# A change to a kernel

A Trainium2 kernel in raw Bass. Each change is traced through the code before it is run; then its result is given, and at the end why.

## The inputs

The reference program's inputs, by name, type and shape:

~~~text
x: float32 [2, 2048, 512]
ctx_1024: float32 [2, 128, 512]
L0_xattn_Wq: float32 [512, 512]
L0_xattn_bq: float32 [512]
L0_xattn_Wk: float32 [512, 512]
L0_xattn_bk: float32 [512]
L0_xattn_Wv: float32 [512, 512]
L0_xattn_bv: float32 [512]
L0_xattn_Wo: float32 [512, 512]
L0_xattn_bo: float32 [512]
L0_ffn_router_w: float32 [16, 512]
L0_ffn_correction_bias: float32 [16]
L0_ffn_gate_w: float32 [16, 512, 128]
L0_ffn_up_w: float32 [16, 512, 128]
L0_ffn_down_w: float32 [16, 128, 512]
L0_ffn_shared_gate_w: float32 [1024, 512]
L0_ffn_shared_up_w: float32 [1024, 512]
L0_ffn_shared_down_w: float32 [512, 1024]
~~~

## The kernel

This version passes the check below. Parts that the changes do not touch are left out, as marked.

~~~python
from contextlib import ExitStack
import numpy as np
import concourse.bass as bass
from concourse import mybir
F32 = mybir.dt.float32
F16 = mybir.dt.float16
ALU = mybir.AluOpType
ACT = mybir.ActivationFunctionType
AX_X = mybir.AxisListType.X
P = 128
B, L, D = 2, 2048, 512
M = 128
TOP_K = int(2 * np.log(L))
E, H = 16, 128
GROUPS, PER_GROUP, TOP_GROUPS, TOP_E = 4, 4, 2, 4
HS = 1024
SH = HS // H
KC = D // P
S = B * L
T = S // P
TB = 4
NB = S // (P * TB)
BLK = P * TB
NA = L // P
PTW = M + L + M
EARLY = L - BLK
EPS = 1e-5
WS = 64.0
NP = S * TOP_E
BLOCKS = (NP + E * (P - 1)) // P + 1
WITH = NB // 2 - 1
FIRST = WITH + 2
SPLIT = E // (FIRST - WITH)
OLD = 2 * TB
OLD_LAST = FIRST * TB - (NB - FIRST - 1) * OLD
TURNS = OLD + TB
RING = 4
ROWS_RING = 6
ID_MID = S / 2.0
ROUND = 12582912.0
GONE = -3.0e38
C_ID, C_ONES, C_J0, C_J1, C_IS, C_T = 0, 128, 132, 260, 388, 516
C_END = C_T + NA * P
R_EXP, R_BLK, R_TRI = 0, E, E + BLOCKS
R_END = R_TRI + P
# ... lines 46 to 52 left out
    scale = 1.0 / (4 * D)
# ... lines 54 to 66 left out
    def __init__(self, engine, semaphore):
        self.engine, self.semaphore, self.count = engine, semaphore, 0
    def start(self, instruction):
        self.count += 1
        instruction.then_inc(self.semaphore, 1)
    def wait(self):
        self.engine.wait_ge(self.semaphore, self.count)
    def done(self, instruction):
        self.start(instruction)
        self.wait()
def build(nc, x, ctxT, wk, wqT, wv, wo, biases, bo, cb, routerT, gu_w, dn_w, const, const_r, out):
    with ExitStack() as ctx:
        def sem(name):
            return ctx.enter_context(nc.semaphore(name))
        KB = 1024
        R1, R2, R3 = 48 * KB, 96 * KB, 65280
        arena = ctx.enter_context(nc.sbuf_tensor("arena", [P, (R1 + R2 + R3) // 4], F32))
        def view(offset, shape, dt=F32):
            n = int(np.prod(shape))
            v = arena[:, offset // 4:(offset + n * (2 if dt == F16 else 4)) // 4]
            if dt != F32:
                v = v.bitcast(dt)
            if len(shape) == 2:
                v = v.rearrange("p (a b) -> p a b", a=shape[0])
            elif len(shape) == 3:
                v = v.rearrange("p (a b c) -> p a b c", a=shape[0], b=shape[1])
            return v
# ... lines 94 to 105 left out
        dn_hi_r, dn_lo_r = view(o + 64 * KB, [E, D], F16), view(o + 80 * KB, [E, D], F16)
        o1 = R1 + R2
        c_sb = view(o1, [C_END])
        vo = view(o1 + 10368, [B, D])
        st = [view(o1 + 14464, [BLK]), view(o1 + 16512, [BLK])]
        s_silu, s_h = view(o1, [BLK]), view(o1 + 2 * KB, [BLK])
        s_hb = view(o1 + 4 * KB, [2, 2, BLK], F16)
        scores = view(o1 + 8 * KB, [T * E])
        xtb_p = arena[:, (o1 + 10368) // 4:(o1 + 10368 + 32 * KB) // 4].bitcast(F16).rearrange(
            "p (j r) -> p j r", j=2)[:, :, 0:2 * KC * BLK].rearrange("p j (n q) -> p j n q", n=2 * KC)
        o2 = o1 + 18560
        pt = [view(o2, [PTW]), view(o2 + PTW * 4, [PTW])]
        hi16 = [view(o2, [TB, D], F16), view(o2 + 32 * KB, [TB, D], F16)]
        lo16 = [view(o2 + 4 * KB, [TB, D], F16), view(o + 76 * KB, [TB, D], F16)]
        biased, tmp, cnt, slot = (view(o2 + 2 * KB * i, [T * E]) for i in range(4))
        xg = view(o2, [4, 2 * D], F16)
        router_rows = view(o2 + 8 * KB, [2 * KC, BLK], F16)
        x1b = view(o2 + 16 * KB, [TB, D])
        row, taken = [view(o2, [L]), view(o2 + 16 * KB, [L])], [view(0, [L]), view(o + 64 * KB, [L])]
        bo_sb = view(o2 + 20 * KB, [D])
        o3 = o2 + 24 * KB
        xn = view(o3, [TB, D])
        g_sb = view(o3 + 8 * KB, [KC, B * M])
        stage = [view(o + 64 * KB, [3 * D]), view(o + 70 * KB, [3 * D])]
        stage_r = [view(o3, [3 * D]), view(o3 + 6 * KB, [3 * D])]
        top8 = view(o + 89 * KB, [T, 8])
        top8_at = view(o + 90 * KB, [T, 8], mybir.dt.uint32)
        top8_e = view(o + 91 * KB, [T, 8])
        picked = [view(o + 92 * KB + KB * i, [T * E], F16) for i in range(TOP_E)]
        hot_row = [view(o2 + KB * i, [TOP_E, P], F16) for i in range(4)]
        hot_blk = [view(o2 + 4 * KB + 2 * BLOCKS * TOP_E * i, [TOP_E, BLOCKS], F16) for i in range(3)]
        hot_blk.append(view(o1 + 8 * KB, [TOP_E, BLOCKS], F16))
        xgT = view(o3, [2, 2 * KC, P], F16)
        xgT_odd = view(o1, [2, 2 * KC, P], F16)
        y_sb = view(o3 + 4 * KB, [2, D])
        r_silu, r_h = view(o3 + 8 * KB, [2, H]), view(o3 + 9 * KB, [2, H])
        r_hb, r_hT = view(o3 + 10 * KB, [2, 2, H], F16), view(o3 + 11 * KB, [2, 2, P], F16)
        ybuf = [view(o + 8 * KB * r, [TOP_E, D]) for r in range(RING)]
        x1c = view(o + 8 * KB * RING, [RING, D])
        o4 = o3 + 12 * KB
        small = view(o4, [(R1 + R2 + R3 - o4) // 4])
        at = [0]
        def little(n, dt=F32):
            words = n if dt != F16 else (n + 1) // 2
            v = small[:, at[0]:at[0] + words]
            at[0] += words
            assert at[0] <= (R1 + R2 + R3 - o4) // 4
            return v if dt == F32 else v.bitcast(dt)
        I32 = mybir.dt.int32
        blocks_e = little(BLOCKS + 8, I32)
        chosen_after = little((T + 1) * E, F16)
        chosen = chosen_after[:, E:]
        bias_sb = little(3 * KC)
        bqk = little(B)
        id16 = little(P, F16)
        early = little(2 * TB * E)
# ... lines 162 to 188 left out
        bank = [ctx.enter_context(nc.psum_tensor(f"bank{i}", [P, 512], F32)) for i in range(8)]
        bank16 = [bk[:, :].bitcast(F16) for bk in bank]
        pt_dram = nc.dram_tensor("pt_dram", [B, P, PTW], F32)
        mean_dram = nc.dram_tensor("mean_dram", [B, L], F32)
        g_dram = nc.dram_tensor("g_dram", [B, M + L], F32)
        xr_dram = nc.dram_tensor("xr_dram", [S, 2 * D], F16)
        x1_dram = nc.dram_tensor("x1_dram", [S, D], F32)
        x1s_dram = nc.dram_tensor("x1s_dram", [S, D], F32)
        y_dram = nc.dram_tensor("y_dram", [BLOCKS * P, D], F32)
# ... lines 198 to 204 left out
        y_tiles = y_dram.rearrange("(n p) d -> n p d", p=P)
        def only(v, i, *rest):
            v = v[(slice(None), bass.ds(i, 1)) + rest]
            names = "abcd"[:len(v.shape) - 1]
            if len(v.shape) == 3:
                return v.rearrange("p a b -> p (a b)")
            return v.rearrange("p a b c -> p (a b) c")
        def item(d, i):
            d = d[bass.ds(i, 1)]
            if len(d.shape) == 3:
                return d.rearrange("a p n -> (a p) n")
            return d.rearrange("a p t n -> (a p) t n")
        def skewed(b, start, pitch, first, end):
            return bass.AP(pt_dram, b * P * PTW + start + first, [[pitch, P], [1, end - first]])
        s_const, s_tables, s_kw2 = sem("identity_in"), sem("tables_in"), sem("wk_in_2")
# ... lines 220 to 247 left out
        s_whi, s_wlo = sem("shared_w_hi"), sem("shared_w_lo")
        s_wrd_r = sem("routed_w_read")
        s_whi_r, s_wlo_r = sem("routed_w_hi"), sem("routed_w_lo")
        s_rt = sem("router_split")
        s_sig, s_chosen, s_rank = sem("scores_ready"), sem("chosen_ready"), sem("ranks_done")
        s_expert = sem("block_experts_ready")
        s_hot, s_hot_used, s_tok = sem("one_hot_ready"), sem("one_hot_used"), sem("tokens_ready")
        s_token_now, s_row_now = sem("tokens_copied"), sem("rows_copied")
        s_ids = sem("token_ids_ready")
        s_dve = sem("dve_step")
        s_xt, s_x1i = sem("xt_in"), sem("x1_in")
        s_sg, s_su, s_ss, s_sh32 = sem("shared_gate"), sem("shared_up"), sem("shared_silu"), sem("shared_h32")
        s_shh, s_shl, s_sd = sem("shared_h_hi"), sem("shared_h_lo"), sem("shared_down")
        s_x1s, s_x1sw = sem("x1s_ready"), sem("x1s_written")
        s_xg = [sem(f"rows_gathered{r}") for r in range(4)]
        s_tx, s_txe = sem("even_rows_turned"), sem("even_rows_turned_saved")
        s_odd = [sem(f"odd_rows_turned{h}") for h in range(2)]
        s_rg, s_rs, s_rh = sem("routed_gate_up"), sem("routed_silu"), sem("routed_h32")
        s_rhh, s_rhl = sem("routed_h_hi"), sem("routed_h_lo")
        s_ht, s_hte, s_rd = sem("routed_h_turned"), sem("routed_h_turned_saved"), sem("routed_down")
        s_ye = sem("y_saved")
        s_yw = [sem("y_written0"), sem("y_written1")]
        s_yg = [sem(f"y_gathered{r}") for r in range(RING)]
        s_x1c = [sem(f"x1s_in{r}") for r in range(RING)]
        s_cmb = sem("result_added")
        s_out = [sem(f"out_written{r}") for r in range(RING)]
        s_out_blk = sem("out_block_written")
        block = ctx.enter_context(nc.Block())
        PARTS = ((0, 0), (0, 1), (1, 0))
        def settled(engine):
            engine.wait_ge(s_const, 16)
        @block.sync
        def _(sp):
            sp.dma_start(ctx_sb, ctxT).then_inc(s_kw, 16)
            sp.dma_start(wk_sb[:, 0:KC // 2, :], wk[:, 0:KC // 2, :]).then_inc(s_kw, 16)
            sp.dma_start(bias_sb, biases).then_inc(s_kw, 16)
            sp.dma_start(wk_sb[:, KC // 2:KC, :], wk[:, KC // 2:KC, :]).then_inc(s_kw2, 16)
            for q in range(NB):
                sp.dma_start(x_sb[:, TB * q:TB * q + TB, :], x_rows[q]).then_inc(s_x[q], 16)
                if q == 0:
                    sp.dma_start(wq_sb, wqT).then_inc(s_qw, 16)
                    sp.dma_start(c_sb[:, 0:C_J0], const[:, 0:C_J0]).then_inc(s_const, 16)
                if q == 1:
# ... lines 291 to 297 left out
            def skew_early(b):
                sp.wait_ge(s_pt_sb, 4 * b + 3)
                sp.dma_start(pt_dram[b][:, M:M + EARLY], pt[b][:, M:M + EARLY]).then_inc(s_ptw[b], 16)
                sp.wait_ge(s_ptw[b], 16)
                if b:
                    sp.wait_ge(s_u, b)
                sp.dma_start(skew_c[:, 0:EARLY - M], skewed(b, 2 * M - 1, PTW - 1, 0, EARLY - M)).then_inc(s_sk[b], 16)
                sp.dma_start(skew_d[:, M:EARLY], skewed(b, 1, PTW + 1, M, EARLY)).then_inc(s_sk[b], 16)
            def skew_late(b):
                sp.wait_ge(s_pt_sb, 4 * (b + 1))
                sp.dma_start(pt_dram[b][:, M + EARLY:PTW], pt[b][:, M + EARLY:PTW]).then_inc(s_ptw[b], 16)
                sp.dma_start(pt_dram[b][:, 0:M], pt[b][:, 0:M]).then_inc(s_ptw[b], 16)
                sp.wait_ge(s_ptw[b], 48)
                sp.dma_start(skew_c[:, EARLY - M:L], skewed(b, 2 * M - 1, PTW - 1, EARLY - M, L)).then_inc(s_sk2[b], 16)
                sp.dma_start(skew_d[:, EARLY:L], skewed(b, 1, PTW + 1, EARLY, L)).then_inc(s_sk2[b], 16)
                sp.dma_start(skew_d[:, 0:M], skewed(b, 1, PTW + 1, 0, M)).then_inc(s_sk2[b], 16)
            def means(b):
                sp.wait_ge(s_mT_sb, b + 1)
                sp.dma_start(mean_dram[b].rearrange("(a p) -> a p", p=P), meanT[0:NA, :]).then_inc(s_mw[b], 16)
                sp.wait_ge(s_mw[b], 16)
                sp.dma_start(row[b][0:1, :], mean_dram[b:b + 1, :]).then_inc(s_row[b], 16)
            def delays(b):
                sp.wait_ge(s_g, b + 1)
                sp.dma_start(g_dram[b:b + 1, M:M + L], row[b][0:1, :]).then_inc(s_gw, 16)
                sp.dma_start(g_dram[b:b + 1, 0:M], row[b][0:1, L - M:L]).then_inc(s_gw, 16)
                sp.wait_ge(s_gw, 32 * (b + 1))
            def circulant(k, j):
                sp.dma_start(st[j], bass.AP(g_dram, (k // (NB // B)) * (M + L) + k % (NB // B) * BLK + 1, [[1, P], [1, BLK]])
                             ).then_inc(s_st[j], 16)
            def x1_out(k):
                sp.wait_ge(s_x1, TB * (k + 1))
                sp.dma_start(x1_rows[k], x_sb[:, k * TB:k * TB + TB, :]).then_inc(s_x1w, 16)
            def second_norm_out(k, j):
                sp.wait_ge(s_hi, k + 1)
                sp.dma_start(xr_rows[k][:, :, 0:D], hi16[j]).then_inc(s_xrw[j], 16)
                sp.wait_ge(s_lo, k + 1)
                sp.dma_start(xr_rows[k][:, :, D:2 * D], lo16[j]).then_inc(s_xrw[j], 16)
            def next_circulant(k, j):
                sp.wait_ge(s_at, TB * (k + 1))
                circulant(k + 2, j)
            def turned(k, dst):
                sp.wait_ge(s_xrw[k % 2], 32 * (k // 2 + 1))
                return sp.dma_start_transpose(dst, xr_dram[k * BLK:(k + 1) * BLK, :])
            def for_router(k):
                sp.wait_ge(s_lg, k)
                turned(k, router_rows).then_inc(s_tp2, 16)
            def turned_in(k, dst):
                sp.wait_ge(s_xt, 16 * k)
                turned(k, dst).then_inc(s_xt, 16)
            def x1_in(k):
                sp.dma_start(x1b, x1_rows[k]).then_inc(s_x1i, 16)
            def x1s_out(k):
                sp.wait_ge(s_x1s, TB * (k + 1))
                sp.dma_start(x1s_rows[k], x1b).then_inc(s_x1sw, 16)
            def routed_weights(n, j):
                if not isinstance(n, int) or n >= 2:
                    sp.wait_ge(s_wlo_r, n - 1)
                sp.dma_start(stage_r[j][:, 0:2 * D], item3(gu_w, SH + n)).then_inc(s_stage_r[j], 16)
                sp.dma_start(stage_r[j][:, 2 * D:3 * D], item3(dn_w, SH + n)).then_inc(s_stage_r[j], 16)
            def item3(d, i):
                return d[bass.ds(i, 1)].rearrange("a p n -> (a p) n")
# ... lines 359 to 410 left out
            def later_turned_in(k):
                turned_in(k + 2, xtb_p[:, (k - WITH) % 2, :, :])
            def next_x1_in(k):
                sp.wait_ge(s_x1sw, 16 * (k + 1))
                x1_in(k + 1)
# ... lines 416 to 423 left out
            def turn_odd(h, gathered, used):
                settled(sp)
                sp.wait_ge(s_xg[2 * h + 1], gathered)
                if used is not None:
                    sp.wait_ge(s_rg, used)
                sp.dma_start_transpose(xgT_odd[:, h, :, :], xg[:, 2 * h + 1, :]).then_inc(s_odd[h], 16)
            def four_blocks(i):
                loop = not isinstance(i, int)
                gathered = sp.to_reg(16 * i + 16) if loop else 16 * i + 16
                for h in range(2):
                    used = 4 * i + (2 * h - 2)
                    turn_odd(h, gathered, sp.to_reg(used) if loop else used)
            sp.wait_ge(s_shl, FIRST * SH)
            for h in range(2):
                turn_odd(h, 16, None)
            four_blocks(1)
            x1s_out(FIRST - 1)
            four_blocks(2)
            later_turned_in(FIRST - 1)
            four_blocks(3)
            next_x1_in(FIRST - 1)
            with sp.Fori(4, BLOCKS // 4) as i:
                four_blocks(i)
            def take(o, j):
                if not isinstance(o, int) or o >= RING:
                    sp.wait_ge(s_out[j], 16 * (o // RING))
                sp.dma_start(x1c[:, j, :], item(x1s_tiles, o)).then_inc(s_x1c[j], 16)
            def results_out(k, old, last):
                for p in range(old):
                    o = (k - FIRST) * OLD + p
                    sp.wait_ge(s_cmb, TOP_E * ((k - FIRST) * TURNS + p + 1))
                    sp.dma_start(item(out_tiles, o), x1c[:, p % RING, :]).then_inc(s_out[p % RING], 16)
                    if not last or p < old - RING:
                        take(o + RING, p % RING)
                sp.wait_ge(s_x1s, TB * (k + 1))
                sp.dma_start(item(out_rows, k), x1b).then_inc(s_out_blk, 16)
            sp.wait_ge(s_rd, BLOCKS)
            for j in range(2):
                sp.wait_ge(s_yw[j], 16 * BLOCKS // 2)
            sp.wait_ge(s_x1sw, 16 * FIRST)
            for o in range(RING):
                take(o, o)
            for k in range(FIRST, NB):
                results_out(k, OLD_LAST if k == NB - 1 else OLD, k == NB - 1)
                if k + 2 < NB:
                    turned_in(k + 2, xtb_p[:, (k - WITH) % 2, :, :])
                sp.wait_ge(s_out_blk, 16 * (k - FIRST + 1))
                if k + 1 < NB:
                    sp.dma_start(x1b, x1_rows[k + 1]).then_inc(s_x1i, 16)
            for r in range(RING):
                sp.wait_ge(s_out[r], 16 * (FIRST * TB // RING))
        @block.tensor
        def _(pe):
            mm, turn = nc.tensor.matmul, nc.tensor.transpose
            def project(dst, lhs, rhs):
                for k in range(KC):
                    last = mm(dst, lhs(k), rhs(k), start=(k == 0), stop=(k == KC - 1))
                last.then_inc(s_mm, 1)
            def turn_first(q):
                for t in range(TB):
                    pe.wait_ge(s_xn, q * TB + t + 1)
                    if q:
                        pe.wait_ge(s_tp_sb, (q - 1) * TB + t + 1)
                    for k in range(KC):
                        last = turn(bank[t][:, k * P:k * P + P], xn[:, t, k * P:k * P + P], c_sb[:, C_ID:C_ID + P])
                    last.then_inc(s_tp, 1)
            def correlate(q):
                pe.wait_ge(s_tp_sb, q * TB + TB)
                if q >= 2:
                    pe.wait_ge(s_pt_sb, q - 1)
                b = q // 4
                for k in range(KC):
                    last = mm(bank[4 + q % 2][:, :], g_sb[:, k, b * M:b * M + M], xnT[q % 2][:, k, :],
                              start=(k == 0), stop=(k == KC - 1))
                last.then_inc(s_pt, 1)
# ... lines 499 to 522 left out
            def skewed_sums(b, tiles):
                for a in tiles:
                    mm(bank[6][:, 2 * a:2 * a + 2], skew_c[:, a * P:a * P + P], c_sb[:, C_ONES:C_ONES + 2],
                       start=True, stop=False)
                    last = mm(bank[6][:, 2 * a:2 * a + 2], skew_d[:, a * P:a * P + P],
                              c_sb[:, C_ONES + 2:C_ONES + 4], start=False, stop=True)
                return last
            def sums_early(b):
                pe.wait_ge(s_sk[b], 32)
                if b:
                    pe.wait_ge(s_u_sb, 3 * b)
                skewed_sums(b, range(1, EARLY // P - 1))
            def sums_late(b):
                pe.wait_ge(s_sk2[b], 48)
                skewed_sums(b, [0, *range(EARLY // P - 1, NA)]).then_inc(s_u, 1)
            def even_parts(b):
                pe.wait_ge(s_u_sb, 3 * (b + 1))
                pe.wait_ge(s_tables, 16)
                if b:
                    pe.wait_ge(s_mT_sb, b)
                e = bank[7][:, 0:2 * NA].rearrange("p (v a) -> p v a", v=2)
                mm(e, c_sb[:, C_ID:C_ID + P], sums, start=True, stop=False)
                mm(e, c_sb[:, C_J0:C_J0 + P], mirrored[:, :, 0:NA], start=False, stop=False)
                mm(e, c_sb[:, C_J1:C_J1 + P], mirrored[:, :, 1:NA + 1], start=False, stop=True).then_inc(s_ev, 1)
            def mean_correlation(b):
                pe.wait_ge(s_ev_sb, 3 * (b + 1))
                m = bank[7][0:NA, 64:64 + P]
                mm(m, even_s, c_sb[:, C_IS:C_IS + P], start=True, stop=False)
                for a in range(NA):
                    last = mm(m, even_w[:, NA - a:2 * NA - a], c_sb[:, C_T + a * P:C_T + a * P + P],
                              start=False, stop=(a == NA - 1))
                last.then_inc(s_mT, 1)
# ... lines 555 to 576 left out
            def attention(n, j, banks):
                pe.wait_ge(s_st[j], 16 * ((n >> 1) + 1))
                for t in range(TB):
                    if t == 2 and banks[t] == 6:
                        pe.wait_ge(s_lgs, n)
                    elif t >= 2 and banks[t] == t - 2:
                        pe.wait_ge(s_x1, t - 1)
                    mm(bank[banks[t]][:, :], st[j][:, t * P:t * P + P], only(vo, n // (NB // B)), start=True, stop=True
                       ).then_inc(s_at, 1)
            def logits(n, rows):
                for t in range(TB):
                    for m, (xv, wp, c) in enumerate((xv, wp, c) for xv, wp in PARTS for c in range(KC)):
                        last = mm(bank[6][:, t * E:t * E + E], rows[:, xv * KC + c, t * P:t * P + P],
                                  (rt_hi, rt_lo)[wp][:, c, :], start=(m == 0), stop=(m == 3 * KC - 1))
                last.then_inc(s_lg, 1)
            def shared_gate_up(k, xt, c, read):
                for g, s_done in ((0, s_sg), (1, s_su)):
                    if read:
                        pe.wait_ge(*read[g])
                    n = 0
                    for xv, wp in PARTS:
                        for kc in range(KC):
                            w = only((gu_hi_s, gu_lo_s)[wp], c, slice(kc * 2 * H + g * H, kc * 2 * H + g * H + H))
                            last = mm(bank[g][:, :], w, xt(xv * KC + kc), start=(n == 0), stop=(n == 3 * KC - 1))
                            n += 1
                    last.then_inc(s_done, 1)
            def used(k, c):
                return (s_ss, k * SH + c), (s_sh32, k * SH + c)
            def added(n):
                return (s_x1, n * TB + 1), (s_x1, n * TB + 2)
            def shared_down(k, c, half, first, final):
                pe.wait_ge(s_shl, k * SH + c + 1)
                for t in range(TB):
                    for n, (hv, wp) in enumerate(PARTS):
                        last = mm(bank[2 + t][:, :], s_hb[:, half, hv, t * P:t * P + P], only((dn_hi_s, dn_lo_s)[wp], c),
                                  start=(first and n == 0), stop=(final and n == 2))
                last.then_inc(s_sd, 1)
# ... lines 614 to 646 left out
            def places():
                pe.wait_ge(s_chosen, 1)
                mm(bank[6][:, :], tri16, chosen, start=True, stop=False)
                for t in range(T - 1, 1, -1):
                    mm(bank[6][:, t * E:T * E], ones16, chosen[:, 0:(T - t) * E], start=False, stop=False,
                       skip_group_check=True)
                mm(bank[6][:, :], ones16, chosen_after[:, 0:T * E], start=False, stop=True)
                for t in range(T):
                    last = mm(bank[7][:, 0:E], ones16, chosen[:, t * E:t * E + E], start=(t == 0), stop=(t == T - 1))
                last.then_inc(s_rank, 1)
            def shared_with_places():
                k, xt = WITH, lambda n: xtb_p[:, 0, n, :]
                pe.wait_ge(s_xt, 16 * (k + 1))
                for c in range(SH):
                    shared_gate_up(k, xt, c, used(k, c))
                    if c == 1:
                        pe.wait_ge(s_x1s, k * TB)
                    if c:
                        shared_down(k, c - 1, (c - 1) % 2, c == 1, False)
                    if c == 3:
                        places()
                shared_down(k, SH - 1, 1, False, True)
            def shared(k, after=None):
                xt = lambda n: only(xtb_p, (k - WITH) % 2, n)
                pe.wait_ge(s_xt, 16 * (k + 1))
# ... lines 672 to 687 left out
            def tokens(c):
                for q in range(4):
                    pe.wait_ge(s_hot, 4 * c + q + 1)
                    for i in range(TOP_E):
                        last = mm(bank[6][:, 0:BLOCKS], hot_row[q][:, i, :], hot_blk[q][:, i, :],
                                  start=(isinstance(c, int) and c == q == i == 0),
                                  stop=(isinstance(c, int) and c == SH - 1 and q == 3 and i == TOP_E - 1))
                    last.then_inc(s_hot_used, 1)
# ... lines 696 to 702 left out
            def experts(at):
                return nc.values_load_multi_w_load_instructions(
                    blocks_e[0:1, bass.ds(at, 8)], engines=[mybir.EngineType.PE], min_val=0, max_val=E - 1,
                    skip_runtime_bounds_check_because="VectorE counts at most E - 1 experts before a block")[1]
            def turn_rows(u, j, fresh):
                pe.wait_ge(s_xg[2 * j], 16 * ((u >> 1) + 1))
                if not fresh:
                    pe.wait_ge(s_txe, u - 1)
                for n in range(2 * KC):
                    last = turn(bank16[j][:, n * P:n * P + P], xg[:, 2 * j, n * P:n * P + P], id16)
                last.then_inc(s_tx, 1)
            def gate_up(s, r, e, fresh):
                j, rows = r % 2, (xgT, xgT_odd)[r % 2]
                if r % 2:
# ... lines 717 to 728 left out
                last.then_inc(s_rg, 1)
            def turn_h(s, j, fresh):
                pe.wait_ge(s_rhl, s + 1)
                if not fresh:
                    pe.wait_ge(s_hte, s - 1)
                for v in range(2):
                    last = turn(bank16[4 + j][:, v * P:v * P + P], r_hb[:, j, v, :], id16)
                last.then_inc(s_ht, 1)
            def down(s, j, e, fresh):
                pe.wait_ge(s_hte, s + 1)
                if not fresh:
                    pe.wait_ge(s_ye, s - 1)
                for n, (hv, wp) in enumerate(PARTS):
                    last = mm(bank[6 + j][:, :], r_hT[:, j, hv, :], only((dn_hi_r, dn_lo_r)[wp], e),
                              start=(n == 0), stop=(n == 2))
                last.then_inc(s_rd, 1)
# ... lines 745 to 749 left out
            turn_h(0, 0, True)
            def four(i, first):
                e = experts(4 * i)
                for n in range(4):
                    s = 4 * i + 1 + n
                    if n % 2:
                        turn_rows(2 * i + 2 + n // 2, n // 2, False)
                    gate_up(s + 1, (n + 2) % 4, e[n + 2], False)
                    turn_h(s, (1 + n) % 2, first and n == 0)
                    down(s - 1, n % 2, e[n], first and n < 2)
# ... lines 760 to 771 left out
            down(BLOCKS - 1, 1, e[3], False)
            pe.wait_ge(s_ye, BLOCKS)
            with pe.Fori(FIRST, NB) as k:
                shared(k)
        @block.scalar
        def _(act):
            A = nc.scalar.activation
# ... lines 779 to 781 left out
            act.wait_ge(s_mm, 5)
            A(bqk, bank[7][:, B * M:B * M + B], ACT.Copy).then_inc(s_mm_sb, 1)
            def save_pt(q):
                b, n = q // 4, q % 4
                act.wait_ge(s_pt, q + 1)
                src, bias = bank[4 + q % 2], bqk[:, b:b + 1]
                if n == 0:
                    A(pt[b][:, M + L:PTW], src[:, 0:M], ACT.Identity, bias=bias)
                if n == 3:
                    A(pt[b][:, 0:M], src[:, BLK - M:BLK], ACT.Identity, bias=bias)
                A(pt[b][:, M + n * BLK:M + (n + 1) * BLK], src[:, :], ACT.Identity, bias=bias).then_inc(s_pt_sb, 1)
            def first_std(q):
                act.wait_ge(s_var, q + 1)
                A(std2[q % 2], var2[q % 2], ACT.Sqrt).then_inc(s_std, 1)
            def save_turned(q):
                for t in range(TB):
                    act.wait_ge(s_tp, q * TB + t + 1)
                    A(xnT[q % 2][:, :, t * P:t * P + P], bank[t][:, :].rearrange("p (k n) -> p k n", k=KC), ACT.Copy
                      ).then_inc(s_tp_sb, 1)
            first_std(0)
            for c in range(KC):
# ... lines 803 to 805 left out
                act.wait_ge(s_mm, 5 + c + 1)
                A(g_sb[:, c, :], bank[4 + c][:, 0:B * M], ACT.Copy).then_inc(s_mm_sb, 1)
            act.wait_ge(s_mm_sb, 9)
            for q in range(1, NB):
# ... lines 810 to 818 left out
            def softmax(b):
                nc.scalar.wait_ge(s_best, b + 1)
                nc.scalar.activation(top_e[0:1, :], best[0:1, :], ACT.Exp, bias=negmax[0:1, :],
                                     accum_out=total[0:1, :]).then_inc(s_exp, 1)
                nc.scalar.activation(row[b][0:1, :], row[b][0:1, :], ACT.Exp, bias=negmax[0:1, :]).then_inc(s_exp, 1)
            softmax(0)
            for b in range(B):
                act.wait_ge(s_mm, 13 + b + 1)
                A(vo[:, b, :], bank[4 + b][:, :], ACT.Copy).then_inc(s_mm_sb, 1)
            def second_std(k):
                act.wait_ge(s_var2, k + 1)
                A(std, var_eps, ACT.Sqrt).then_inc(s_std2, 1)
            def second_hi(k, j):
                act.wait_ge(s_xn2, TB * (k + 1))
                if not isinstance(k, int) or k >= 2:
                    act.wait_ge(s_xrw[j], 32 * (k >> 1))
                A(hi16[j], xn, ACT.Copy).then_inc(s_hi, 1)
            def save_logits(k):
                act.wait_ge(s_lg, k + 1)
                dst = early if isinstance(k, int) and k < 2 else scores
                A(dst[:, bass.ds(k * TB * E, TB * E)], bank[6][:, 0:TB * E], ACT.Copy).then_inc(s_lgs, 1)
            def shared_weights_hi(n):
                act.wait_ge(s_stage[n % 2], 32 * (n // 2 + 1))
                A(gu_hi_s[:, n, :], stage[n % 2][:, 0:2 * D], ACT.Copy, scale=WS)
                A(dn_hi_s[:, n, :], stage[n % 2][:, 2 * D:3 * D], ACT.Copy, scale=WS).then_inc(s_whi, 1)
            def silu(k, c):
                n = k * SH + c
                act.wait_ge(s_sg, n + 1)
                act.wait_ge(s_sh32, n)
                A(s_silu, bank[0][:, :], ACT.Silu, scale=1.0 / WS).then_inc(s_ss, 1)
            def h_hi(k, c, h, fresh):
                n = k * SH + c
                act.wait_ge(s_sh32, n + 1)
                if not fresh:
                    act.wait_ge(s_sd, n - 1)
                A(s_hb[:, h, 0, :], s_h, ACT.Copy).then_inc(s_shh, 1)
            act.wait_ge(s_g, 1)
            shared_weights_hi(0)
# ... lines 857 to 864 left out
            shared_weights_hi(3)
            def with_attention(i, first):
                a, s = 2 * i, i - 1
                for c in range(SH):
                    silu(s, c)
                    if c % TB == 0:
                        second_std(a + c // TB)
                    h_hi(s, c, c % 2, first and c < 2)
                    if c % TB == 1:
                        second_hi(a + c // TB, c // TB)
                    if first and c < SH - TB:
                        shared_weights_hi(TB + c)
                    if first and c == 5:
                        softmax(1)
                    if c % TB == 3:
                        save_logits(a + c // TB)
            with_attention(1, True)
            with act.Fori(2, NB // 2) as i:
                with_attention(i, False)
            act.wait_ge(s_lgs, NB)
            for src in (early, scores[:, 2 * TB * E:]):
                at_col = 0 if src is early else 2 * TB * E
                A(scores[:, at_col:at_col + src.shape[1]], src, ACT.Sigmoid, scale=1.0 / WS).then_inc(s_sig, 1)
            def shared_chunk(k, c, h):
                silu(k, c)
                h_hi(k, c, h, False)
            def routed_weights_hi(n, j):
                w = stage_r[j]
                act.wait_ge(s_stage_r[j], 32 * ((n >> 1) + 1))
                A(only(gu_hi_r, n), w[:, 0:2 * D], ACT.Copy, scale=WS)
                A(only(dn_hi_r, n), w[:, 2 * D:3 * D], ACT.Copy, scale=WS).then_inc(s_wrd_r, 1)
                act.wait_ge(s_wrd_r, n + 1)
                A(w, w, ACT.Copy, scale=WS).then_inc(s_whi_r, 1)
            act.wait_ge(s_x1w, 16 * NB)
            act.wait_ge(s_xn2, TB * NB)
            with act.Fori(WITH, FIRST) as k:
                with act.Fori(0, SH // 2) as i:
                    for h in range(2):
                        shared_chunk(k, 2 * i + h, h)
                        routed_weights_hi((k - WITH) * SPLIT + 2 * i + h, h)
            def silu_hi(s, j, fresh, out):
                act.wait_ge(s_rg, s + 1)
                if not fresh:
                    act.wait_ge(s_rh, s - 1)
                A(r_silu[:, j, :], bank[2 + j][:, 0:H], ACT.Silu, scale=1.0 / WS).then_inc(s_rs, 1)
                if out is not None:
                    y_out(out, 1 - j)
                act.wait_ge(s_rh, s + 1)
                if not fresh:
                    act.wait_ge(s_ht, s - 1)
                A(r_hb[:, j, 0, :], r_h[:, j, :], ACT.Copy).then_inc(s_rhh, 1)
            def save_y(s, j, half):
                act.wait_ge(s_rd, s + 1)
                if not isinstance(half, int) or half:
                    act.wait_ge(s_yw[j], 16 * half)
                A(y_sb[:, j, :], bank[6 + j][:, :], ACT.Copy, scale=1.0 / WS).then_inc(s_ye, 1)
            def y_out(s, j):
                act.wait_ge(s_ye, s + 1)
                act.dma_start(item(y_tiles, s), y_sb[:, j, :]).then_inc(s_yw[j], 16)
            def four_blocks(i, first):
                for n in range(4):
                    silu_hi(4 * i + 2 + n, n % 2, False, None if first and n == 0 else 4 * i + n - 1)
                    save_y(4 * i + n, n % 2, 2 * i + n // 2)
            silu_hi(0, 0, True, None)
            silu_hi(1, 1, True, None)
            four_blocks(0, True)
            with act.Fori(1, BLOCKS // 4 - 1) as i:
                four_blocks(i, False)
            for n in range(2):
                silu_hi(BLOCKS - 2 + n, n, False, BLOCKS - 5 + n)
                save_y(BLOCKS - 4 + n, n, BLOCKS // 2 - 2)
            for n in range(2):
                y_out(BLOCKS - 3 + n, 1 - n)
                save_y(BLOCKS - 2 + n, n, BLOCKS // 2 - 1)
            y_out(BLOCKS - 1, 1)
            with act.Fori(FIRST, NB) as k:
                for c in range(SH):
                    shared_chunk(k, c, c % 2)
        @block.vector
        def _(dve):
            link = Links(dve, s_dve)
            V = nc.vector
            def save_sums(b):
                dve.wait_ge(s_u, b + 1)
                u = bank[6][:, 0:2 * NA].rearrange("p (a v) -> p v a", v=2)
                V.tensor_copy(sums, u).then_inc(s_u_sb, 1)
                V.tensor_copy(mirrored[:, :, 0:1], u[:, :, 0:1]).then_inc(s_u_sb, 1)
                V.tensor_copy(mirrored[:, :, 1:NA + 1], u[:, :, ::-1]).then_inc(s_u_sb, 1)
            def save_even(b):
                dve.wait_ge(s_ev, b + 1)
                V.tensor_copy(even_s, bank[7][:, 0:NA]).then_inc(s_ev_sb, 1)
                V.tensor_copy(even_w[:, 0:NA], bank[7][:, NA:2 * NA]).then_inc(s_ev_sb, 1)
                V.tensor_copy(even_w[:, NA:2 * NA], bank[7][:, NA:2 * NA]).then_inc(s_ev_sb, 1)
            def save_mean(b):
                dve.wait_ge(s_mT, b + 1)
                if b:
                    dve.wait_ge(s_mw[0], 16)
                V.tensor_copy(meanT[0:NA, :], bank[7][0:NA, 64:64 + P]).then_inc(s_mT_sb, 1)
            def delays(b, part):
# ... lines 964 to 970 left out
                if part == 2:
                    link.start(V.memset(best[0:1, TOP_K:16], GONE))
                    link.start(V.tensor_scalar(negmax[0:1, :], best[0:1, 0:1], -1.0, None, ALU.mult))
                    link.wait()
                    V.match_replace(k, best[0:1, 8:16], k, GONE).then_inc(s_best, 1)
# ... lines 976 to 981 left out
            def moments(q):
                dve.wait_ge(s_x[q], 16)
                for t in range(TB):
                    link.start(V.bn_stats(stats[:, t, :], x_sb[:, q * TB + t, :]))
                link.wait()
                if q >= 2:
                    dve.wait_ge(s_xn, (q - 1) * TB)
                for t in range(TB):
                    link.start(V.bn_aggr(mv2[q % 2][:, t, :], stats[:, t, :]))
                link.wait()
                V.tensor_scalar(var2[q % 2], mv2[q % 2][:, :, 1], EPS, None, ALU.add).then_inc(s_var, 1)
            def normalise(q):
                m, r = mv2[q % 2], rstd2[q % 2]
                dve.wait_ge(s_std, q + 1)
                link.done(V.reciprocal(r, std2[q % 2]))
                for t in range(TB):
                    if q:
                        dve.wait_ge(s_tp, (q - 1) * TB + t + 1)
                    V.tensor_scalar(xn[:, t, :], x_sb[:, q * TB + t, :], m[:, t, 0:1], r[:, t:t + 1],
                                    ALU.subtract, ALU.mult).then_inc(s_xn, 1)
# ... lines 1002 to 1012 left out
            link.done(V.tensor_scalar(rt_hi, r3, WS, None, ALU.mult))
            V.scalar_tensor_tensor(rt_lo, r3, WS, rt_hi, ALU.mult, ALU.subtract).then_inc(s_rt, 1)
            V.tensor_copy(id16, c_sb[:, C_ID:C_ID + P]).then_inc(s_rt, 1)
            V.tensor_copy(tri16, cr_sb[:, R_TRI:R_TRI + P])
# ... lines 1017 to 1023 left out
            def x1_stage(k, banks):
# ... lines 1025 to 1036 left out
                dve.wait_ge(s_mv, k * TB + TB)
                V.tensor_scalar(var_eps, mv[:, :, 1], EPS, None, ALU.add).then_inc(s_var2, 1)
            def norm_stage(k):
                dve.wait_ge(s_std2, k + 1)
                V.reciprocal(rstd, std).then_inc(s_rstd, 1)
                dve.wait_ge(s_rstd, k + 1)
                dve.wait_ge(s_hi, k)
                dve.wait_ge(s_lo, k)
                for t in range(TB):
                    V.tensor_scalar(xn[:, t, :], only(x_sb, k * TB + t), mv[:, t, 0:1], rstd[:, t:t + 1],
                                    ALU.subtract, ALU.mult).then_inc(s_xn2, 1)
            def shared_chunk(k, c, h, fresh=False):
                n = k * SH + c
                dve.wait_ge(s_ss, n + 1)
                dve.wait_ge(s_su, n + 1)
                if not fresh:
                    dve.wait_ge(s_shh, n)
                    dve.wait_ge(s_shl, n)
                V.scalar_tensor_tensor(s_h, bank[1][:, :], 1.0 / WS, s_silu, ALU.mult, ALU.mult).then_inc(s_sh32, 1)
                dve.wait_ge(s_shh, n + 1)
                V.tensor_tensor(s_hb[:, h, 1, :], s_h, s_hb[:, h, 0, :], ALU.subtract).then_inc(s_shl, 1)
            def shared_sum(k):
                dve.wait_ge(s_sd, SH * (k + 1))
                dve.wait_ge(s_x1i, 16 * (k + 1))
                for t in range(TB):
                    V.scalar_tensor_tensor(x1b[:, t, :], bank[2 + t][:, :], 1.0 / WS, x1b[:, t, :], ALU.mult, ALU.add
                                           ).then_inc(s_x1s, 1)
            def shared_weights_lo(n):
                dve.wait_ge(s_whi, n + 1)
                V.scalar_tensor_tensor(gu_lo_s[:, n, :], stage[n % 2][:, 0:2 * D], WS, gu_hi_s[:, n, :],
                                       ALU.mult, ALU.subtract)
                V.scalar_tensor_tensor(dn_lo_s[:, n, :], stage[n % 2][:, 2 * D:3 * D], WS, dn_hi_s[:, n, :],
                                       ALU.mult, ALU.subtract).then_inc(s_wlo, 1)
# ... lines 1070 to 1081 left out
            for n in range(2, TB):
                shared_weights_lo(n)
            def with_attention(i, first):
                a, s = 2 * i, i - 1
                x1_stage(a, (0, 1, 6, 7))
# ... lines 1087 to 1101 left out
            def tiles(v, n=E):
                return v.rearrange("p (t e) -> p t e", e=n)
# ... lines 1104 to 1161 left out
            def whole(v, src, low):
                link.done(V.tensor_scalar(v, src, 1.0 / P, low, ALU.mult, ALU.add))
                link.done(V.tensor_scalar(v, v, ROUND, ROUND, ALU.add, ALU.subtract))
# ... lines 1165 to 1210 left out
            dve.wait_ge(s_hot_used, T)
            V.tensor_scalar(token_of, bank[6][:, 0:BLOCKS], ID_MID, None, ALU.add).then_inc(s_tok, 1)
            shared_sum(WITH + 1)
            def save_rows(u, j, fresh):
                dve.wait_ge(s_tx, u + 1)
                if not fresh:
                    dve.wait_ge(s_rg, 2 * u - 3)
                V.tensor_copy(xgT[:, j, :, :], bank16[j].rearrange("p (n q) -> p n q", n=2 * KC)).then_inc(s_txe, 1)
            def save_h(s, j, fresh):
                dve.wait_ge(s_ht, s + 1)
                if not fresh:
                    dve.wait_ge(s_rd, s - 1)
                V.tensor_copy(r_hT[:, j, :, :], bank16[4 + j][:, 0:2 * P].rearrange("p (v q) -> p v q", v=2)
                              ).then_inc(s_hte, 1)
            def hidden(s, j, fresh):
                dve.wait_ge(s_rs, s + 1)
                if not fresh:
                    dve.wait_ge(s_rhh, s - 1)
                    dve.wait_ge(s_rhl, s - 1)
                V.scalar_tensor_tensor(r_h[:, j, :], bank[2 + j][:, H:2 * H], 1.0 / WS, r_silu[:, j, :], ALU.mult, ALU.mult
                                       ).then_inc(s_rh, 1)
                dve.wait_ge(s_rhh, s + 1)
                V.tensor_tensor(r_hb[:, j, 1, :], r_h[:, j, :], r_hb[:, j, 0, :], ALU.subtract).then_inc(s_rhl, 1)
# ... lines 1234 to 1265 left out
            def last_shared(k, old):
                turns = old + TB
                for c in range(SH):
                    shared_chunk(k, c, c % 2)
                    for p in range(c * turns // SH, (c + 1) * turns // SH):
                        combine(k, p, old)
                dve.wait_ge(s_cmb, TOP_E * ((k - FIRST) * TURNS + turns))
                shared_sum(k)
# ... lines 1274 to 1277 left out
        def _(pool):
# ... lines 1279 to 1284 left out
            def second_norm_lo(k, j):
                pool.wait_ge(s_hi, k + 1)
                if not isinstance(k, int) or k >= 2:
                    pool.wait_ge(s_xrw[j], 32 * (k >> 1))
                pool.tensor_tensor(lo16[j], xn, hi16[j], ALU.subtract).then_inc(s_lo, 1)
            def shared_weights_in(n):
                pool.dma_start(stage[n % 2][:, 0:2 * D], gu_w[n]).then_inc(s_stage[n % 2], 16)
                pool.dma_start(stage[n % 2][:, 2 * D:3 * D], dn_w[n]).then_inc(s_stage[n % 2], 16)
            def next_weights(n):
                pool.wait_ge(s_wlo, n - 1)
                shared_weights_in(n)
# ... lines 1296 to 1308 left out
            def routed_weights_lo(n, j):
                pool.wait_ge(s_whi_r, n + 1)
                pool.tensor_tensor(only(gu_lo_r, n), stage_r[j][:, 0:2 * D], only(gu_hi_r, n), ALU.subtract)
                pool.tensor_tensor(only(dn_lo_r, n), stage_r[j][:, 2 * D:3 * D], only(dn_hi_r, n), ALU.subtract
                                   ).then_inc(s_wlo_r, 1)
            for first in (0, E // 2):
                if first:
                    pool.wait_ge(s_expert, 1)
                with pool.Fori(first // 2, (first + E // 2) // 2) as i:
                    for j in range(2):
                        routed_weights_lo(2 * i + j, j)
            pool.wait_ge(s_tok, 1)
            row3 = row_of.rearrange("p (i t) -> p i t", i=TOP_E)
            def copy_tokens(s, r):
                pool.tensor_copy(token_now[:, r:r + 1], token_of[:, bass.ds(s, 1)]).then_inc(s_token_now, 1)
            def gather(s, r, fresh, last):
                if not fresh:
                    if r % 2:
                        pool.wait_ge(s_odd[r % 4 // 2], 16 * (s >> 2))
                    else:
                        pool.wait_ge(s_tx, (s - 2) >> 1)
                pool.wait_ge(s_token_now, s + 1)
                if not last:
                    copy_tokens(s + 1, (r + 1) % 8)
                pool.indirect_dma_start(
                    out=xg[:, r % 4, :], out_offset=None, in_=xr_dram[:, :],
                    in_offset=bass.IndirectOffsetOnAxis(ap=token_now[:, r:r + 1], axis=0)).then_inc(s_xg[r % 4], 16)
            copy_tokens(0, 0)
            for r in range(8):
                gather(r, r, r < 4, False)
            with pool.Fori(1, BLOCKS // 8 - 1) as i:
                for r in range(8):
                    gather(8 * i + r, r, False, False)
            for r in range(8):
                gather(BLOCKS - 8 + r, r, False, r == 7)
            for j in range(2):
                pool.wait_ge(s_yw[j], 16 * BLOCKS // 2)
            pool.wait_ge(s_rd, BLOCKS)
            def copy_rows(i, p, old):
                m = i * OLD + p if p < old else (FIRST + i) * TB + p - old
                pool.tensor_copy(row_now[:, p % ROWS_RING, :].unsqueeze(2), row3[:, :, bass.ds(m, 1)]).then_inc(s_row_now, 1)
            def gather_y(i, p, old):
                n = i * TURNS + p
                if not isinstance(n, int) or n >= RING:
                    pool.wait_ge(s_cmb, TOP_E * (n - (RING - 1)))
                pool.wait_ge(s_row_now, n + 1)
                if not isinstance(n, int) or n + 1 < T:
                    copy_rows(i + (p + 1) // TURNS, (p + 1) % TURNS, old)
                for e in range(TOP_E):
                    pool.indirect_dma_start(
                        out=ybuf[p % RING][:, e, :], out_offset=None, in_=y_dram[:, :],
                        in_offset=bass.IndirectOffsetOnAxis(ap=row_now[:, p % ROWS_RING, e:e + 1], axis=0)).then_inc(s_yg[p % RING], 16)
            copy_rows(0, 0, OLD)
            for p in range(TURNS):
                gather_y(0, p, OLD)
            with pool.Fori(1, NB - FIRST - 1) as i:
                for p in range(TURNS):
                    gather_y(i, p, OLD)
            for p in range(OLD_LAST + TB):
                gather_y(NB - FIRST - 1, p, OLD_LAST)
def kernel(x, ctx_1024, L0_xattn_Wq, L0_xattn_bq, L0_xattn_Wk, L0_xattn_bk, L0_xattn_Wv, L0_xattn_bv,
# ... lines 1370 to 1373 left out
    def chunks(w):
        w = np.asarray(w)
        return np.ascontiguousarray(w.reshape(-1, P, w.shape[-1]).transpose(1, 0, 2))
    def columns(v):
        return np.asarray(v).reshape(-1, P).T
    def rows(v):
        return np.ascontiguousarray(np.broadcast_to(np.asarray(v)[None, :], (P, len(v))))
    ctx = np.asarray(ctx_1024)[:, ::-1, :].reshape(B * M, D)
    gate = np.concatenate([np.asarray(L0_ffn_shared_gate_w).reshape(SH, H, D).transpose(0, 2, 1),
# ... lines 1383 to 1402 left out
    args = {n: nc.dram_tensor(f"in_{n}", a.shape, F32, kind="ExternalInput").ap() for n, a in arrays.items()}
    out = nc.dram_tensor("out", (S, D), F32, kind="ExternalOutput").ap()
# ... lines 1405 to 1408 left out
~~~

## The check

Each version is built for the chip and then run in the instruction-level simulator with its race detector on. The run must end, and the outputs must be finite and agree with the reference within bounds. A version can fail by a data race, a semaphore race, a deadlock, NaN or inf, wrong values, a read of memory that it has not written, or a refusal by the build. The simulator fills memory that was never written with NaN and refuses most reads of bytes that still belong to an earlier tile.

## Change 1, to the kernel above

~~~diff
--- before.py
+++ after.py
@@ -137,7 +137,7 @@
         hot_blk.append(view(o1 + 8 * KB, [TOP_E, BLOCKS], F16))
         xgT = view(o3, [2, 2 * KC, P], F16)
         xgT_odd = view(o1, [2, 2 * KC, P], F16)
-        y_sb = view(o3 + 4 * KB, [2, D])
+        y_sb = [view(o3 + 4 * KB, [D]), view(o3 + 6 * KB, [D]), view(o1 + 4 * KB, [D]), view(o1 + 6 * KB, [D])]
         r_silu, r_h = view(o3 + 8 * KB, [2, H]), view(o3 + 9 * KB, [2, H])
         r_hb, r_hT = view(o3 + 10 * KB, [2, 2, H], F16), view(o3 + 11 * KB, [2, 2, P], F16)
         ybuf = [view(o + 8 * KB * r, [TOP_E, D]) for r in range(RING)]
@@ -266,7 +266,7 @@
         s_rhh, s_rhl = sem("routed_h_hi"), sem("routed_h_lo")
         s_ht, s_hte, s_rd = sem("routed_h_turned"), sem("routed_h_turned_saved"), sem("routed_down")
         s_ye = sem("y_saved")
-        s_yw = [sem("y_written0"), sem("y_written1")]
+        s_yw = [sem(f"y_written{r}") for r in range(4)]
         s_yg = [sem(f"y_gathered{r}") for r in range(RING)]
         s_x1c = [sem(f"x1s_in{r}") for r in range(RING)]
         s_cmb = sem("result_added")
@@ -459,7 +459,8 @@
                 sp.dma_start(item(out_rows, k), x1b).then_inc(s_out_blk, 16)
             sp.wait_ge(s_rd, BLOCKS)
             for j in range(2):
-                sp.wait_ge(s_yw[j], 16 * BLOCKS // 2)
+                sp.wait_ge(s_yw[j], 16 * BLOCKS // 4)
+                sp.wait_ge(s_yw[j + 2], 16 * BLOCKS // 4)
             sp.wait_ge(s_x1sw, 16 * FIRST)
             for o in range(RING):
                 take(o, o)
@@ -902,41 +903,43 @@
                     for h in range(2):
                         shared_chunk(k, 2 * i + h, h)
                         routed_weights_hi((k - WITH) * SPLIT + 2 * i + h, h)
-            def silu_hi(s, j, fresh, out):
+            def silu_hi(s, j, fresh, out, r):
                 act.wait_ge(s_rg, s + 1)
                 if not fresh:
                     act.wait_ge(s_rh, s - 1)
                 A(r_silu[:, j, :], bank[2 + j][:, 0:H], ACT.Silu, scale=1.0 / WS).then_inc(s_rs, 1)
                 if out is not None:
-                    y_out(out, 1 - j)
+                    y_out(out, r)
                 act.wait_ge(s_rh, s + 1)
                 if not fresh:
                     act.wait_ge(s_ht, s - 1)
                 A(r_hb[:, j, 0, :], r_h[:, j, :], ACT.Copy).then_inc(s_rhh, 1)
-            def save_y(s, j, half):
+            def save_y(s, r, turn):
                 act.wait_ge(s_rd, s + 1)
-                if not isinstance(half, int) or half:
-                    act.wait_ge(s_yw[j], 16 * half)
-                A(y_sb[:, j, :], bank[6 + j][:, :], ACT.Copy, scale=1.0 / WS).then_inc(s_ye, 1)
-            def y_out(s, j):
+                if not isinstance(turn, int) or turn:
+                    act.wait_ge(s_yw[r], 16 * turn)
+                A(y_sb[r], bank[6 + r % 2][:, :], ACT.Copy, scale=1.0 / WS).then_inc(s_ye, 1)
+            def y_out(s, r):
                 act.wait_ge(s_ye, s + 1)
-                act.dma_start(item(y_tiles, s), y_sb[:, j, :]).then_inc(s_yw[j], 16)
+                act.dma_start(item(y_tiles, s), y_sb[r]).then_inc(s_yw[r], 16)
             def four_blocks(i, first):
                 for n in range(4):
-                    silu_hi(4 * i + 2 + n, n % 2, False, None if first and n == 0 else 4 * i + n - 1)
-                    save_y(4 * i + n, n % 2, 2 * i + n // 2)
-            silu_hi(0, 0, True, None)
-            silu_hi(1, 1, True, None)
+                    silu_hi(4 * i + 2 + n, n % 2, False, None if first and n == 0 else 4 * i + n - 1, (n + 3) % 4)
+                    save_y(4 * i + n, n, i)
+            silu_hi(0, 0, True, None, None)
+            silu_hi(1, 1, True, None, None)
             four_blocks(0, True)
             with act.Fori(1, BLOCKS // 4 - 1) as i:
                 four_blocks(i, False)
             for n in range(2):
-                silu_hi(BLOCKS - 2 + n, n, False, BLOCKS - 5 + n)
-                save_y(BLOCKS - 4 + n, n, BLOCKS // 2 - 2)
-            for n in range(2):
-                y_out(BLOCKS - 3 + n, 1 - n)
-                save_y(BLOCKS - 2 + n, n, BLOCKS // 2 - 1)
-            y_out(BLOCKS - 1, 1)
+                silu_hi(BLOCKS - 2 + n, n, False, BLOCKS - 5 + n, (n + 3) % 4)
+                save_y(BLOCKS - 4 + n, n, BLOCKS // 4 - 1)
+            for n in range(2, 4):
+                y_out(BLOCKS - 5 + n, n - 1)
+                save_y(BLOCKS - 4 + n, n, BLOCKS // 4 - 1)
+            y_out(BLOCKS - 1, 3)
+            for r in (2, 3):
+                act.wait_ge(s_yw[r], 16 * BLOCKS // 4)
             with act.Fori(FIRST, NB) as k:
                 for c in range(SH):
                     shared_chunk(k, c, c % 2)
@@ -1341,8 +1344,8 @@
                     gather(8 * i + r, r, False, False)
             for r in range(8):
                 gather(BLOCKS - 8 + r, r, False, r == 7)
-            for j in range(2):
-                pool.wait_ge(s_yw[j], 16 * BLOCKS // 2)
+            for r in range(4):
+                pool.wait_ge(s_yw[r], 16 * BLOCKS // 4)
             pool.wait_ge(s_rd, BLOCKS)
             def copy_rows(i, p, old):
                 m = i * OLD + p if p < old else (FIRST + i) * TB + p - old
~~~

### Trace

1. The diff, hunk by hunk.
 - `y_sb`: one `[2, D]` view becomes four `[D]` views, two at o3 + 4/6 KB and two at o1 + 4/6 KB.
 - `s_yw`: two semaphores become four.
 - SP tail: waits on all four at `16 * BLOCKS // 4`, before `take`.
 - ACT: `silu_hi` gets a slot `r`; `save_y` and `y_out` index `y_sb[r]` and `s_yw[r]`, and the bank is `6 + r % 2`. Loop arguments and tail are rewritten, and two waits are added before the last `Fori(FIRST, NB)`.
 - Pool: waits on the four semaphores before the y gathers.

2. Constants. S = 4096, T = 32, NB = 8, WITH = 3, FIRST = 5. NP = 16384 and BLOCKS = (16384 + 2032) // 128 + 1 = 144. Each of four slots serves 36 blocks. `16 * BLOCKS // 4` evaluates left to right: 2304 // 4 = 576 = 16 * 36. A full round is 16 per DMA, so 576 is exactly the total of each semaphore.

3. Bytes of the slots. D floats are 2 KB. Slots 0 and 1 cover o3 + 4 KB to o3 + 8 KB, the bytes of the old view. `xgT` ends at o3 + 4 KB (2 * 8 * 128 * 2 B = 4 KB) and `r_silu` starts at o3 + 8 KB. Slots 2 and 3 cover o1 + 4 KB to o1 + 8 KB. `xgT_odd` is o1 to o1 + 4 KB and does not touch them. `scores` and `hot_blk[3]` start at o1 + 8 KB. `xtb_p` starts at o1 + 10368. What does lie there is `s_hb`, `view(o1 + 4 * KB, [2, 2, BLK], F16)`, exactly 4 KB, and the older constants of `c_sb` (10256 B). The constants already share their bytes with `s_hb`, which was written over them long before the routed blocks. So `s_hb` is the one live neighbour, in both directions of time.

4. Can slot 2 be written while shared block 4 still uses `s_hb`? The first write is `save_y(2, 2, 0)`, which waits `s_rd` >= 3. `down` issues that increment after `pe.wait_ge(s_hte, s + 1)`. `s_hte` comes only from `save_h` on VectorE. That function is defined, and so called, after `shared_sum(WITH + 1)` in the VectorE stream. `shared_sum(4)` waits `s_sd` >= 8 * 5 = 40, the last `shared_down` of block 4. Each `shared_down` in turn waited `s_shl`, the VectorE write into `s_hb` that follows its read of the high half. ACT's own `h_hi` writes were awaited through `s_shh`. So every reader and writer of `s_hb` for k = 3 and 4 precedes the first `s_rd`. The lines of `shared` that are left out cannot undo this chain, since it passes through `s_sd` >= 40. Closed.

5. Can `s_hb` be written for k = 5 while slots 2 or 3 are still being read by DMA? ACT's next writer is `h_hi` in `Fori(FIRST, NB)`. Before it stands `for r in (2, 3): act.wait_ge(s_yw[r], 16 * BLOCKS // 4)`, meaning all 36 DMAs of each slot. Both final DMAs are issued before these waits. VectorE's write of `s_hb[:, h, 1, :]` waits `s_shh` >= n + 1, from ACT's later copy. PE's read waits `s_shl`. Slots 0 and 1 need no such wait from ACT, because no shared buffer covers o3 + 4 KB. Reads of `s_hb` find freshly written float16 in both halves, so no float32 leftovers are read.

6. Slot numbers in the loop. First trip, `four_blocks(0, True)`: n = 0 sends nothing and saves block 0 in slot 0. n = 1 sends block 0 from slot (1 + 3) % 4 = 0 and saves 1 in slot 1. n = 2 sends 1 from slot 1 and saves 2 in slot 2. n = 3 sends 2 from slot 2 and saves 3 in slot 3. Middle trip i = 7: n = 0 sends block 27 from slot 3 (27 % 4 = 3) and saves 28 in slot 0. Last trip of the Fori is i = 34: sends 135 to 138, saves 136 to 139, and `silu_hi` reaches 141.

7. Tail. n = 0: `silu_hi(142)`, send 139 from slot 3, save 140 in slot 0, turn 35. n = 1: `silu_hi(143)`, send 140 from slot 0, save 141 in slot 1. Then n = 2: send 141 from slot 1, save 142 in slot 2; n = 3: send 142 from slot 2, save 143 in slot 3; finally send 143 from slot 3. Blocks 0 to 143 are each saved and sent once.

8. Can a wait hang or pass early? `save_y(4 * i + n, n, i)` waits 16 * i on its slot. Slot 0 in trip i needs i sends; the i-th, block 4(i - 1), was issued at n = 1 of trip i - 1. Slot 3 at n = 3 needs block 4i - 1, issued at n = 0 of the same trip. In the tail, slots 2 and 3 at turn 35 need blocks 138 and 139, both already issued. A slot's next DMA follows the wait for its previous one, so never are two in flight on one semaphore. The Trainium skill's DMA page warns that two DMAs in flight sharing a semaphore can fill each other's count; one semaphore per slot avoids that here.

9. Does the send see the saved data? `y_out` waits `s_ye` >= s + 1, which is attached to the ACT copy itself. At most one save is outstanding per send, as saves come in block order.

10. PSUM. `save_y` reads `bank[6 + r % 2]`; r = s % 4 gives s % 2. PE's `down(s - 1, n % 2, ...)` with s - 1 = 4i + n writes the same bank. Its guard `s_ye` >= s - 1 is unchanged, and so are the number and order of `s_ye` increments. Copying PSUM to float32 in SBUF is legal for ScalarE.

11. Operands. `view(offset, [D])` yields [P, D] as `st` does; `item(y_tiles, s)` is also [P, D]. The index `r` is a Python integer everywhere; `silu_hi` with `out` None never uses its None `r`. No use of `y_sb[:, j, :]` remains in the printed lines.

12. Consumers of `y_dram`. Pool waits 576 on all four before any gather. SP's pair of waits covers indices 0, 1, 2, 3 and these totals are reachable. Nothing still waits for the old 1152 in the printed code. Two more semaphores are added; part of the list is left out, and the Trainium skill's limit is 256 per core, with nothing printed near it.

13. Weighing. The riskiest new access is ACT's float32 write over `s_hb` and the later reuse of those bytes. Entry closes with `shared_sum(WITH + 1)` ahead of `save_h`; exit closes with the added waits on `s_yw[2]` and `s_yw[3]`. Counts and slots agree from first to last trip. No fault stands on the printed lines, so the forecast is that the version passes.

Verdict before the run: it passes the check (chance of passing: 93 in 100).

### Result

The version passed the check. It also gave the right result on a Trainium2 chip.

## Why change 1 passed

A near version failed with a data race:

~~~text
RaceCondition: Single-core race (core 0)
WRITE(arena) without proper synchronization with prior op READ(arena) that updates y_written2 to 576, but this WRITE only waited on y_written2 >= 560. The prior op is SDMA packets on HWDGE queue of Activation (qActDynamicHW) engines 0,1,2,3,4,5,6,7,8,9,10,11,12,13,14,15 (#142 on engine 0).
Prior Instruction I-4816 : ACT DMACopy wait:S[y_saved]>=143 out=[dt.float32@y_dram_set+9306112:[[512, 128], [1, 512]]] in=[dt.float32@arena_set+37888:[[53184, 128], [1, 512]]] queue=qActDynamicHW mode=Copy oob_is_err=True cce_op=AluOpType.bypass single_packet=False ant_dge_precooked=True  update:S[y_written2]+=16
[cut]
~~~

From that version to this one:

~~~diff
--- before.py
+++ after.py
@@ -460,5 +460,6 @@
             sp.wait_ge(s_rd, BLOCKS)
             for j in range(2):
-                sp.wait_ge(s_yw[j], 16 * BLOCKS // 2)
+                sp.wait_ge(s_yw[j], 16 * BLOCKS // 4)
+                sp.wait_ge(s_yw[j + 2], 16 * BLOCKS // 4)
             sp.wait_ge(s_x1sw, 16 * FIRST)
             for o in range(RING):
@@ -938,4 +939,6 @@
                 save_y(BLOCKS - 4 + n, n, BLOCKS // 4 - 1)
             y_out(BLOCKS - 1, 3)
+            for r in (2, 3):
+                act.wait_ge(s_yw[r], 16 * BLOCKS // 4)
             with act.Fori(FIRST, NB) as k:
                 for c in range(SH):
~~~

The easiest place to break is slots 2 and 3 of `y_sb`. They lie at o1 + 4 KB to o1 + 8 KB, exactly the bytes of `s_hb`, which shared blocks use before and after the routed ones.

Entry is closed by order. The first `save_y` into slot 2 waits for `s_rd`, which needs `save_h`, and VectorE reaches that only after `shared_sum(WITH + 1)` has waited for `s_sd` >= 40.

Exit needs the added `act.wait_ge(s_yw[r], 16 * BLOCKS // 4)`. Without it, ACT's last wait on `s_yw[2]` is `save_y(142, 2, 35)`, 16 * 35 = 560.

The near version shows it. Its prior read is at arena element 37888, byte 151552 = 148 KB = o1 + 4 KB, and y_dram offset 9306112 / 65536 is block 142, the 36th send of slot 2 (576). The message does not name the write; it is likely `h_hi` of k = 5, c = 0, into `s_hb`.

The deciding rule, that a DMA's read must be over, and the engine ordered after it, before that engine overwrites its bytes, is in the message and matches the Trainium skill on the full increment.

The near version's SP wait for 1152 could never be met, as each semaphore ends at 576; that hang is not run.

The trace in hindsight. Step 5 decided it: it placed the two added waits before `h_hi` of k = 5 and counted all 36 sends per slot. Step 4 closed the entry. Recounted: 576 = 16 * 36, `s_sd` 40 = 8 * 5, the last loop trip i = 34 saves 136 to 139. Step 4 passed over the left-out lines of `shared`, but its chain runs through printed waits. Step 12 left the semaphore total open because part of the list is not printed; the pass settles that the build accepts it. The chip run agrees with the forecast.

To carry over. When more buffer slots are placed over bytes that another phase uses, check entry and exit: before that phase writes again, the write must be ordered after each slot's last DMA, as here by a wait for its full count, and not just after the one its last reuse needed.
